# A change to a kernel

A Trainium2 kernel in raw Bass. Each change is traced through the code before it is run; then its result is given, and at the end why.

## The inputs

The reference program's inputs, by name, type and shape:

~~~text
r_dense_t: float32 [512, 256]
ids: int32 [512, 26]
tbl_0: float32 [1000, 64]
tbl_1: float32 [125000, 64]
tbl_2: float32 [1000, 64]
tbl_3: float32 [12500, 64]
tbl_4: float32 [12500, 64]
tbl_5: float32 [12500, 64]
tbl_6: float32 [1000, 64]
tbl_7: float32 [12500, 64]
tbl_8: float32 [1000, 64]
tbl_9: float32 [1250, 64]
tbl_10: float32 [125000, 64]
tbl_11: float32 [1250, 64]
tbl_12: float32 [1250, 64]
tbl_13: float32 [1000, 64]
tbl_14: float32 [1000, 64]
tbl_15: float32 [1250, 64]
tbl_16: float32 [1000, 64]
tbl_17: float32 [1250, 64]
tbl_18: float32 [125000, 64]
tbl_19: float32 [1000, 64]
tbl_20: float32 [1250, 64]
tbl_21: float32 [1000, 64]
tbl_22: float32 [12500, 64]
tbl_23: float32 [1000, 64]
tbl_24: float32 [1000, 64]
tbl_25: float32 [1000, 64]
W_top1: float32 [768, 512]
b_top1: float32 [512]
W_top2: float32 [512, 256]
b_top2: float32 [256]
W_top3: float32 [256, 1]
L0_rec_Wd: float32 [128, 256]
L0_rec_gd: float32 [128]
L0_rec_bd: float32 [128]
L0_rec_Ws: float32 [128, 64]
L0_rec_gs: float32 [128]
L0_rec_bs: float32 [128]
L0_rec_Wsi: float32 [32, 26]
L0_rec_gsi: float32 [32]
L0_rec_bsi: float32 [32]
L0_rec_Wl: float32 [512, 528]
L0_rec_gl: float32 [512]
L0_rec_bl: float32 [512]
~~~

## The kernel

This version passes the check below.

~~~python
from contextlib import ExitStack
import numpy as np
import concourse.bass as bass
from concourse import mybir
ALU = mybir.AluOpType
ACT = mybir.ActivationFunctionType
AX = mybir.AxisListType
F32 = mybir.dt.float32
I32 = mybir.dt.int32
P = 128
VOCAB = [1000, 125000, 1000, 12500, 12500, 12500, 1000, 12500, 1000, 1250, 125000, 1250, 1250, 1000,
         1000, 1250, 1000, 1250, 125000, 1000, 1250, 1000, 12500, 1000, 1000, 1000]
NF = len(VOCAB)
D = 64
EW = 128
PR = 32
B = 512
CHUNKS = B // P
HALF = P // 2
TILES = HALF * NF // P
QUARTERS = 4
QB = HALF // QUARTERS
SLOTS = CHUNKS * QUARTERS
SPAN = 6
MAXD = 512
USED = 384
DENSE = 256
H1 = 512
H2 = 256
KZ = PR * PR // P
KU = USED // P
KD = DENSE // P
EPS = 1e-5
def first_sample(t):
    return P * t // NF
def tiles_of(q):
    end = [-(-(q1 + 1) * QB * NF // P) for q1 in range(QUARTERS)]
    begin = end[q - 1] if q else 0
    return begin, end[q] - begin
def mix_parts(q):
    parts = []
    for t in range(TILES):
        lo = max(q * QB, first_sample(t))
        hi = min((q + 1) * QB, (P * (t + 1) - 1) // NF + 1)
        if lo < hi:
            parts.append((t, lo - first_sample(t), lo - q * QB, hi - lo))
    return parts
PACK = {}
for _name, _width in (("eye", P), ("ws", EW), ("wsi", PR), ("gsi", PR), ("bsi", PR), ("gs", 1), ("gd", 1), ("bd", 1),
                      ("gl", USED // P), ("bl", USED // P), ("b1", H1 // P), ("b2", H2 // P), ("w3", H2 // P)):
    _at = max([end for _, end in PACK.values()], default=0)
    PACK[_name] = (_at, _at + _width)
PACKED = max(end for _, end in PACK.values())
def tower(nc, table, ids, offs, small, mixw, dense_t, wd_t, wl, w1, w2, out):
    with ExitStack() as ctx:
        def sb(name, shape, dt=F32):
            return ctx.enter_context(nc.sbuf_tensor(name, shape, dt))
        def psum(name, shape):
            return ctx.enter_context(nc.psum_tensor(name, shape, F32))
        def sem(name):
            return ctx.enter_context(nc.semaphore(name))
        turn_ps = psum("turn_ps", [P, 512])
        quad_ps = psum("quad_ps", [P, 512])
        mix_ps = psum("mix_ps", [P, 512])
        dots_ps = psum("dots_ps", [P, 512])
        proj_ps = psum("proj_ps", [P, 2, 2, 512])
        o_ps = [turn_ps[:], quad_ps[:], mix_ps[:], proj_ps[:, 0, 0, :]]
        bl_ps = mix_ps
        dense_ps = [proj_ps[:, 1, 0, :], proj_ps[:, 1, 1, :], proj_ps[:, 0, 0, :], proj_ps[:, 0, 1, :]]
        ovar_ps = proj_ps[:, 1, 0, :]
        h1_ps = [dots_ps[:], proj_ps[:, 0, 1, :], proj_ps[:, 1, 1, :], ovar_ps]
        h2_ps = o_ps[0:2]
        y_ps = o_ps[2][0:1, :]
        ids_sb = sb("ids_sb", [P, CHUNKS * TILES * 2], I32)
        offs_sb = sb("offs_sb", [P, CHUNKS * TILES * 2], I32)
        rows_sb = sb("rows_sb", [P, CHUNKS * TILES * 2], I32)
        e_rows = sb("e_rows", [P, TILES, 2 * D])
        e_unit = sb("e_unit", [P, TILES, 2 * D])
        e_cols = sb("e_cols", [P, 2, 4 * P])
        e_prod = sb("e_prod", [P, 4 * 2, D])
        var_n = sb("var_n", [P, 8])
        std_n = sb("std_n", [P, 8])
        rstd_n = sb("rstd_n", [P, 8])
        f_sb = sb("f_sb", [D + 1, 2, 2, 512])
        y_sq = sb("y_sq", [P, 2 * QB, PR])
        var_p = sb("var_p", [P, 2 * QB])
        std_p = sb("std_p", [P, 2 * QB])
        rstd_p = sb("rstd_p", [P, 2 * QB])
        y_a = sb("y_a", [P, 2 * QB, PR])
        y_b = sb("y_b", [P, 2 * QB, PR])
        feats = sb("feats", [P, 2, 2 * QB, PR + 1])
        z_mine = sb("z_mine", [P, CHUNKS, PR, PR])
        z_pairs = sb("z_pairs", [P, CHUNKS, 4, KZ, PR])
        small_sb = sb("small_sb", [P, PACKED])
        eye_sb, ws_sb, wsi_sb, gsi_sb, bsi_sb, gs_sb, gd_sb, bd_sb, gl_sb, bl_sb, b1_sb, b2_sb, w3_sb = (
            small_sb[:, begin:end] for begin, end in PACK.values())
        ones = sb("ones", [P, P])
        eps = sb("eps", [P, 1])
        mixw_sb = sb("mixw_sb", [P, TILES * SPAN, PR])
        mixw_mean = sb("mixw_mean", [P, TILES * SPAN])
        wsi_mean = sb("wsi_mean", [NF, 1])
        wsi_c = sb("wsi_c", [NF, PR])
        ws_mean = sb("ws_mean", [D, 1])
        ws_c = sb("ws_c", [D, EW])
        ws_rows = sb("ws_rows", [EW, 2, D])
        ws_grows = sb("ws_grows", [EW, D])
        gram = sb("gram", [P, P])
        proj_w = sb("proj_w", [D + 1, EW])
        dense_sb = sb("dense_sb", [P, KD, B])
        wd_sb = sb("wd_sb", [P, KD, EW])
        wd_mean = sb("wd_mean", [P, KD])
        wd_c = sb("wd_c", [P, KD, EW])
        x_sq = sb("x_sq", [P, B])
        x_std = sb("x_std", [P, B])
        x_rstd = sb("x_rstd", [P, B])
        x_unit = sb("x_unit", [P, B])
        x_sb = sb("x_sb", [P, B])
        wl_sb = sb("wl_sb", [P, KZ, MAXD])
        wl_mean = sb("wl_mean", [P, KZ])
        w1_sb = sb("w1_sb", [P, KU + KD, H1])
        w1_g = sb("w1_g", [P, KU, H1])
        b1_all = sb("b1_all", [P, H1 // P])
        w2_sb = sb("w2_sb", [P, H1 // P, H2])
        o_sq = sb("o_sq", [P, MAXD // P, B])
        o_std = sb("o_std", [P, B])
        o_rstd = sb("o_rstd", [P, B])
        h1_sum = o_sq
        z_unit = sb("z_unit", [P, KU, B])
        h1_dense = sb("h1_dense", [P, H1 // P, B])
        h1_sb = sb("h1_sb", [P, H1 // P, B])
        h2_sb = sb("h2_sb", [P, H2 // P, B])
        y_out = sb("y_out", [1, B])
        ids_in, small_in, mixw_in, dense_in = sem("ids_in"), sem("small_in"), sem("mixw_in"), sem("dense_in")
        w1_in, wl_in, w2_in, out_done = sem("w1_in"), sem("wl_in"), sem("w2_in"), sem("out_done")
        gathered = [sem(f"gathered{q}") for q in range(QUARTERS)]
        rows_ready = sem("rows_ready")
        consts = sem("consts")
        prep_dve, prep_pe, prep_act = sem("prep_dve"), sem("prep_pe"), sem("prep_act")
        turned, cols_ready, quad_done, var_ready, std_ready, unit_ready = (
            sem(n) for n in ("turned", "cols_ready", "quad_done", "var_ready", "std_ready", "unit_ready"))
        mixed, f_ready, projected, sq_ready, ssq_ready, stdp_ready = (
            sem(n) for n in ("mixed", "f_ready", "projected", "sq_ready", "ssq_ready", "stdp_ready"))
        y_ready, x_placed, dotted, z_saved, z_moved = (
            sem(n) for n in ("y_ready", "x_placed", "dotted", "z_saved", "z_moved"))
        chain = sem("chain")
        prod_done, rstdn_done, rstdp_done, y_unit, y_gained = (
            sem(n) for n in ("prod_done", "rstdn_done", "rstdp_done", "y_unit", "y_gained"))
        o_done, osq_done, ovar_done, ostd_done, zu_done = (
            sem(n) for n in ("o_done", "osq_done", "ovar_done", "ostd_done", "zu_done"))
        bl_done, b1_ready, dense_done, dense_saved, wl_mean_ready, wl_ready, w1_ready, h1_summed = (
            sem(n) for n in ("bl_done", "b1_ready", "dense_done", "dense_saved", "wl_mean_ready", "wl_ready",
                             "w1_ready", "h1_summed"))
        h1_done, h1_ready, h2_done, h2_ready, top_done, y_done = (
            sem(n) for n in ("h1_done", "h1_ready", "h2_done", "h2_ready", "top_done", "y_done"))
        block = ctx.enter_context(nc.Block())
        def slots(eng, stages, extra=()):
            latest = max(late for late, _ in stages)
            extra = dict(extra)
            def slot(chunk, q, s=None):
                for late, stage in stages:
                    if s is None or 0 <= s - late < SLOTS:
                        stage(chunk + (q - late) // QUARTERS, (q - late) % QUARTERS)
                if s in extra:
                    extra[s]()
            peeled = -(-latest // QUARTERS) * QUARTERS
            for s in range(peeled):
                slot(s // QUARTERS, s % QUARTERS, s)
            with eng.Fori(peeled // QUARTERS, CHUNKS) as chunk:
                for q in range(QUARTERS):
                    slot(chunk, q)
            for s in range(SLOTS, SLOTS + latest):
                slot(s // QUARTERS, s % QUARTERS, s)
        def wait(eng, semaphore, count):
            if not isinstance(count, int) or count > 0:
                eng.wait_ge(semaphore, count)
        @block.sync
        def _(sp):
            sp.dma_start(ids_sb[:], ids).then_inc(ids_in, 16)
            sp.dma_start(offs_sb[:], offs).then_inc(ids_in, 16)
            sp.dma_start(small_sb[:], small).then_inc(small_in, 16)
            sp.dma_start(wd_sb[:], wd_t).then_inc(dense_in, 16)
            sp.dma_start(dense_sb[:], dense_t).then_inc(dense_in, 16)
            sp.dma_start(mixw_sb[:], mixw).then_inc(mixw_in, 16)
            sp.dma_start(w1_sb[:], w1).then_inc(w1_in, 16)
            sp.dma_start(wl_sb[:], wl).then_inc(wl_in, 16)
            sp.dma_start(w2_sb[:], w2).then_inc(w2_in, 16)
            with sp.Fori(0, CHUNKS) as chunk:
                sp.wait_ge(z_saved, chunk * QUARTERS + QUARTERS)
                for k in range(4):
                    for c in range(4):
                        sp.dma_start(
                            z_pairs[PR * c:PR * (c + 1), bass.ds(chunk, 1), k, :, :],
                            z_mine[PR * k:PR * (k + 1), bass.ds(chunk, 1), KZ * c:KZ * (c + 1), :],
                        ).then_inc(z_moved, 16)
            sp.wait_ge(y_done, 1)
            sp.dma_start(out, y_out[:]).then_inc(out_done, 16)
            sp.wait_ge(out_done, 16)
        @block.gpsimd
        def _(pool):
            pool.memset(ones[:], 1.0).then_inc(consts, 1)
            pool.memset(eps[:], EPS).then_inc(consts, 1)
            pool.memset(gram[:], 0.0).then_inc(consts, 1)
            pool.wait_ge(rows_ready, 1)
            for chunk in range(CHUNKS):
                for q in range(QUARTERS):
                    wait(pool, unit_ready, QUARTERS * (chunk - 1) + q + 1)
                    t0, nt = tiles_of(q)
                    for t in range(t0, t0 + nt):
                        for ab in range(2):
                            col = (chunk * TILES + t) * 2 + ab
                            pool.indirect_dma_start(
                                out=e_rows[:, t, D * ab:D * (ab + 1)], out_offset=None, in_=table,
                                in_offset=bass.IndirectOffsetOnAxis(ap=rows_sb[:, col:col + 1], axis=0),
                            ).then_inc(gathered[q], 16)
        @block.tensor
        def _(pe):
            pe.wait_ge(small_in, 16)
            pe.wait_ge(consts, 3)
            pe.wait_ge(prep_dve, 2)
            pe.matmul(quad_ps[:, 0:PR], ones[0:NF, :], wsi_c[:], start=True, stop=True).then_inc(prep_pe, 1)
            pe.transpose(turn_ps[:, 0:D], ws_c[:], eye_sb[0:D, 0:D]).then_inc(prep_pe, 1)
            pe.wait_ge(prep_act, 2)
            pe.matmul(mix_ps[:, 0:D], ws_rows[:].rearrange("p a d -> p (a d)"), ws_rows[:, 0, :], start=True,
                      stop=True).then_inc(prep_pe, 1)
            pe.wait_ge(prep_act, 3)
            pe.transpose(dots_ps[0:D, 0:EW], ws_grows[:], eye_sb).then_inc(prep_pe, 1)
            pe.wait_ge(dense_in, 32)
            pe.wait_ge(prep_dve, 3)
            for j in range(KD):
                mm = pe.matmul(proj_ps[:, 0, 0, :], wd_c[:, j, :], dense_sb[:, j, :], start=(j == 0), stop=(j == KD - 1))
            mm.then_inc(prep_pe, 1)
            pe.wait_ge(prep_act, 4)
            pe.matmul(proj_ps[:, 0, 1, :], ones[:], x_sq[:], start=True, stop=True).then_inc(prep_pe, 1)
            pe.wait_ge(prep_act, 7)
            pe.wait_ge(prep_dve, 8)
            def top_dense():
                pe.wait_ge(w1_in, 16)
                for j in range(H1 // P):
                    for c in range(KU):
                        mm = pe.matmul(bl_ps[:, j:j + 1], w1_sb[:, c, P * j:P * (j + 1)], bl_sb[:, c:c + 1],
                                       start=(c == 0), stop=(c == KU - 1))
                mm.then_inc(bl_done, 1)
                for j in range(H1 // P):
                    for c in range(KD):
                        mm = pe.matmul(dense_ps[j], w1_sb[:, KU + c, P * j:P * (j + 1)], dense_sb[:, c, :],
                                       start=(c == 0), stop=(c == KD - 1))
                    mm.then_inc(dense_done, 1)
            def banks_back():
                pe.wait_ge(b1_ready, 1)
                pe.wait_ge(dense_saved, H1 // P)
            def turn(chunk, q):
                t0, nt = tiles_of(q)
                s = chunk * QUARTERS + q
                pe.wait_ge(gathered[q], chunk * (32 * nt) + 32 * nt)
                wait(pe, cols_ready, s)
                for t in range(nt):
                    mm = pe.transpose(turn_ps[:, P * t:P * (t + 1)], e_rows[:, t0 + t, :], eye_sb)
                mm.then_inc(turned, 1)
            def mix(chunk, q):
                s = chunk * QUARTERS + q
                pe.wait_ge(unit_ready, s + 1)
                wait(pe, f_ready, 2 * s)
                for n, (t, lo, at, number) in enumerate(mix_parts(q)):
                    mm = pe.matmul(mix_ps[:, PR * at:PR * (at + number)], e_unit[:, t, :],
                                   mixw_sb[:, SPAN * t + lo:SPAN * t + lo + number, :].rearrange("k b p -> k (b p)"),
                                   start=(n == 0), stop=(n == len(mix_parts(q)) - 1), skip_group_check=True)
                mm.then_inc(mixed, 1)
            def quad(chunk, q):
                _, nt = tiles_of(q)
                s = chunk * QUARTERS + q
                pe.wait_ge(cols_ready, s + 1)
                wait(pe, var_ready, s)
                for t in range(nt):
                    mm = pe.matmul(quad_ps[:, P * t:P * (t + 1)], e_cols[:, q % 2, P * t:P * (t + 1)], gram[:],
                                   start=True, stop=True)
                mm.then_inc(quad_done, 1)
            def dots(chunk, q):
                s = chunk * QUARTERS + q
                pe.wait_ge(y_ready, s + 1)
                pe.wait_ge(x_placed, s + 1)
                wait(pe, z_saved, s)
                for g in range(2 * QB // 4):
                    for k in range(4):
                        f = feats[:, q % 2, 4 * g + k, :]
                        mm = pe.matmul(dots_ps[PR * k:PR * (k + 1), PR * g:PR * (g + 1)], f[:, 1:PR + 1], f[:, 0:PR],
                                       start=True, stop=True)
                mm.then_inc(dotted, 1)
            def project(chunk, q):
                s = chunk * QUARTERS + q
                wait(pe, y_ready, s - 1)
                for ab in range(2):
                    pe.wait_ge(f_ready, 2 * s + ab + 1)
                    pe.matmul(proj_ps[:, q % 2, ab, :], proj_w[:], f_sb[:, q % 2, ab, :], start=True,
                              stop=True).then_inc(projected, 1)
            def chunks_o(j, first, number):
                for c in range(KZ):
                    mm = pe.matmul(o_ps[j][:, P * first:P * (first + number)], wl_sb[:, c, P * j:P * (j + 1)],
                                   z_pairs[:, first:first + number, :, c, :].rearrange("p s k g -> p (s k) g"),
                                   start=(c == 0), stop=(c == KZ - 1))
                return mm
            def early_o(j):
                if j == 0:
                    pe.wait_ge(wl_ready, 1)
                    pe.wait_ge(z_moved, 16 * 16 * (CHUNKS - 1))
                    pe.wait_ge(cols_ready, SLOTS)
                if j == 1:
                    pe.wait_ge(var_ready, SLOTS)
                if j == 2:
                    pe.wait_ge(f_ready, 2 * SLOTS)
                chunks_o(j, 0, CHUNKS - 1)
            slots(pe, [(1, quad), (2, mix), (0, turn), (4, dots), (2, project)],
                  extra=[(0, top_dense), (1, banks_back)] + [(SLOTS + 1 + j, lambda j=j: early_o(j)) for j in range(3)])
            pe.wait_ge(y_unit, SLOTS)
            chunks_o(3, 0, CHUNKS - 1)
            pe.wait_ge(z_moved, 16 * 16 * CHUNKS)
            for j in range(MAXD // P):
                chunks_o(j, CHUNKS - 1, 1).then_inc(o_done, 1)
            for j in range(MAXD // P):
                pe.wait_ge(osq_done, j + 1)
                mm = pe.matmul(ovar_ps, ones[:], o_sq[:, j, :], start=(j == 0), stop=(j == MAXD // P - 1))
            mm.then_inc(ovar_done, 1)
            pe.wait_ge(z_saved, SLOTS)
            pe.wait_ge(w1_ready, 1)
            pe.wait_ge(w2_in, 16)
            for j in range(H1 // P):
                if j == H1 // P - 1:
                    pe.wait_ge(ostd_done, 1)
                for c in range(KU):
                    pe.wait_ge(zu_done, c + 1)
                    mm = pe.matmul(h1_ps[j], w1_g[:, c, P * j:P * (j + 1)], z_unit[:, c, :], start=(c == 0),
                                   stop=(c == KU - 1))
                mm.then_inc(h1_done, 1)
            for c in range(H1 // P):
                pe.wait_ge(h1_ready, c + 1)
                for j in range(H2 // P):
                    mm = pe.matmul(h2_ps[j], w2_sb[:, c, P * j:P * (j + 1)], h1_sb[:, c, :], start=(c == 0),
                                   stop=(c == H1 // P - 1), skip_group_check=True)
                    if c == H1 // P - 1:
                        mm.then_inc(h2_done, 1)
            for c in range(H2 // P):
                pe.wait_ge(h2_ready, c + 1)
                mm = pe.matmul(y_ps, w3_sb[:, c:c + 1], h2_sb[:, c, :], start=(c == 0), stop=(c == H2 // P - 1))
            mm.then_inc(top_done, 1)
        @block.scalar
        def _(act):
            act.wait_ge(small_in, 16)
            act.wait_ge(consts, 3)
            act.wait_ge(prep_pe, 1)
            for half in range(2):
                for ab in range(2):
                    last = act.copy(f_sb[D:D + 1, half, ab, :].rearrange("p (b q) -> p b q", q=PR),
                                    quad_ps[D:D + 1, 0:PR].unsqueeze(1).to_broadcast([1, QB, PR]))
            last.then_inc(prep_act, 1)
            act.wait_ge(prep_pe, 2)
            act.copy(ws_rows[:], turn_ps[:, 0:D].unsqueeze(1).to_broadcast([P, 2, D])).then_inc(prep_act, 1)
            act.activation(ws_grows[:], turn_ps[:, 0:D], ACT.Copy, scale=gs_sb[:, 0:1]).then_inc(prep_act, 1)
            act.wait_ge(prep_pe, 5)
            act.activation(x_sq[:], proj_ps[:, 0, 0, :], ACT.Square).then_inc(prep_act, 1)
            act.wait_ge(prep_pe, 6)
            act.activation(x_std[:], proj_ps[:, 0, 1, :], ACT.Sqrt, bias=eps[:, 0:1], scale=1.0 / EW).then_inc(prep_act, 1)
            act.wait_ge(prep_pe, 3)
            act.copy(gram[0:D, 0:D], mix_ps[0:D, 0:D])
            act.copy(gram[D:P, D:P], mix_ps[D:P, 0:D]).then_inc(prep_act, 1)
            act.wait_ge(prep_pe, 4)
            act.copy(proj_w[D:D + 1, :], ws_sb[D:D + 1, :])
            act.copy(proj_w[0:D, :], dots_ps[0:D, 0:EW]).then_inc(prep_act, 1)
            def square(chunk, q):
                s = chunk * QUARTERS + q
                act.wait_ge(projected, 2 * s + 2)
                wait(act, ssq_ready, s)
                act.activation(y_sq[:].rearrange("p b q -> p (b q)"),
                               proj_ps[:, q % 2, :, :].rearrange("p a n -> p (a n)"), ACT.Square).then_inc(sq_ready, 1)
            def save_cols(chunk, q):
                _, nt = tiles_of(q)
                s = chunk * QUARTERS + q
                act.wait_ge(turned, s + 1)
                wait(act, quad_done, s - 1)
                act.copy(e_cols[:, q % 2, 0:P * nt], turn_ps[:, 0:P * nt]).then_inc(cols_ready, 1)
            def save_f(chunk, q):
                s = chunk * QUARTERS + q
                act.wait_ge(mixed, s + 1)
                wait(act, projected, 2 * s - 2)
                for ab in range(2):
                    act.copy(f_sb[0:D, q % 2, ab, :], mix_ps[D * ab:D * (ab + 1), :]).then_inc(f_ready, 1)
            def root_n(chunk, q):
                s = chunk * QUARTERS + q
                act.wait_ge(var_ready, s + 1)
                act.activation(std_n[:], var_n[:], ACT.Sqrt, bias=eps[:, 0:1], scale=1.0 / EW).then_inc(std_ready, 1)
            def root_p(chunk, q):
                s = chunk * QUARTERS + q
                act.wait_ge(ssq_ready, s + 1)
                act.activation(std_p[:], var_p[:], ACT.Sqrt, bias=eps[:, 0:1], scale=1.0 / PR).then_inc(stdp_ready, 1)
            def place_x(chunk, q):
                s = chunk * QUARTERS + q
                act.wait_ge(prep_dve, 8)
                wait(act, dotted, s - 1)
                x = x_sb[:].rearrange("p (s k q a i) -> p s k q a i", s=CHUNKS, k=4, q=QUARTERS, a=2)
                for ab in range(2):
                    src = x[:, bass.ds(chunk, 1), :, q, ab, :].rearrange("p s k i -> p (s i) k")
                    last = act.copy(feats[:, q % 2, QB * ab:QB * (ab + 1), 0].rearrange("p (i k) -> p i k", k=4), src)
                last.then_inc(x_placed, 1)
            def save_z(chunk, q):
                s = chunk * QUARTERS + q
                act.wait_ge(dotted, s + 1)
                n = 2 * QB // 4
                act.copy(z_mine[:, bass.ds(chunk, 1), :, n * q:n * (q + 1)].rearrange("p s c g -> p (s c) g"),
                         dots_ps[:, 0:PR * n].rearrange("p (g c) -> p c g", c=PR)).then_inc(z_saved, 1)
            def save_dense():
                act.wait_ge(b1_ready, 1)
                for j in range(H1 // P):
                    act.wait_ge(dense_done, j + 1)
                    act.activation(h1_dense[:, j, :], dense_ps[j], ACT.Identity,
                                   bias=b1_all[:, j:j + 1]).then_inc(dense_saved, 1)
            def centre_wl():
                act.wait_ge(wl_mean_ready, 1)
                for c in range(KZ):
                    last = act.activation(wl_sb[:, c, :], wl_sb[:, c, :], ACT.Identity, bias=wl_mean[:, c:c + 1])
                last.then_inc(wl_ready, 1)
            def gain_w1():
                for c in range(KU):
                    last = act.activation(w1_g[:, c, :], w1_sb[:, c, :], ACT.Copy, scale=gl_sb[:, c:c + 1])
                last.then_inc(w1_ready, 1)
            slots(act, [(3, square), (3, root_p), (2, save_f), (1, root_n), (0, save_cols), (3, place_x), (4, save_z)],
                  extra=[(0, save_dense), (2, centre_wl), (3, gain_w1)])
            for j in range(MAXD // P):
                act.wait_ge(o_done, j + 1)
                act.activation(o_sq[:, j, :], o_ps[j], ACT.Square).then_inc(osq_done, 1)
            act.wait_ge(ovar_done, 1)
            act.activation(o_std[:], ovar_ps, ACT.Sqrt, bias=eps[:, 0:1], scale=1.0 / MAXD).then_inc(ostd_done, 1)
            for j in range(H1 // P):
                act.wait_ge(h1_summed, j + 1)
                act.activation(h1_sb[:, j, :], h1_sum[:, j, :], ACT.Relu).then_inc(h1_ready, 1)
            for j in range(H2 // P):
                act.wait_ge(h2_done, j + 1)
                act.activation(h2_sb[:, j, :], h2_ps[j], ACT.Relu, bias=b2_sb[:, j:j + 1]).then_inc(h2_ready, 1)
            act.wait_ge(top_done, 1)
            act.copy(y_out[:], y_ps).then_inc(y_done, 1)
        @block.vector
        def _(dve):
            links = [0]
            def link(instruction):
                links[0] += 1
                instruction.then_inc(chain, 1)
                dve.wait_ge(chain, links[0])
            def centre(out, in_, mean, width):
                link(dve.tensor_reduce(mean, in_, AX.X, ALU.add))
                link(dve.tensor_scalar(mean, mean, 1.0 / width, None, ALU.mult))
                return dve.tensor_tensor(out, in_, mean.unsqueeze(2).to_broadcast(list(in_.shape)), ALU.subtract)
            dve.wait_ge(ids_in, 32)
            dve.tensor_tensor(rows_sb[:], ids_sb[:], offs_sb[:], ALU.add).then_inc(rows_ready, 1)
            dve.wait_ge(small_in, 16)
            centre(ws_c[:].unsqueeze(1), ws_sb[0:D, :].unsqueeze(1), ws_mean[:], EW).then_inc(prep_dve, 1)
            centre(wsi_c[:].unsqueeze(1), wsi_sb[0:NF, :].unsqueeze(1), wsi_mean[:], PR).then_inc(prep_dve, 1)
            dve.wait_ge(dense_in, 32)
            centre(wd_c[:], wd_sb[:], wd_mean[:], EW).then_inc(prep_dve, 1)
            dve.wait_ge(mixw_in, 16)
            centre(mixw_sb[:], mixw_sb[:], mixw_mean[:], PR).then_inc(prep_dve, 1)
            dve.wait_ge(prep_act, 5)
            dve.reciprocal(x_rstd[:], x_std[:]).then_inc(prep_dve, 1)
            dve.wait_ge(prep_dve, 5)
            dve.tensor_tensor(x_unit[:], proj_ps[:, 0, 0, :], x_rstd[:], ALU.mult).then_inc(prep_dve, 1)
            dve.wait_ge(prep_dve, 6)
            dve.tensor_scalar(x_sb[:], x_unit[:], gd_sb[:, 0:1], bd_sb[:, 0:1], ALU.mult, ALU.add).then_inc(prep_dve, 1)
            dve.memset(var_n[:], 1.0).then_inc(prep_dve, 1)
            dve.wait_ge(prep_dve, 8)
            def variance_p(chunk, q):
                s = chunk * QUARTERS + q
                dve.wait_ge(sq_ready, s + 1)
                wait(dve, stdp_ready, s)
                dve.tensor_reduce(var_p[:], y_sq[:], AX.X, ALU.add).then_inc(ssq_ready, 1)
            def variance_n(chunk, q):
                t0, nt = tiles_of(q)
                s = chunk * QUARTERS + q
                dve.wait_ge(quad_done, s + 1)
                wait(dve, std_ready, s)
                dve.wait_ge(gathered[q], chunk * (32 * nt) + 32 * nt)
                dve.tensor_tensor(e_prod[:, 0:2 * nt, :].rearrange("p a d -> p (a d)"), quad_ps[:, 0:P * nt],
                                  e_rows[:, t0:t0 + nt, :].rearrange("p t d -> p (t d)"), ALU.mult).then_inc(prod_done, 1)
                dve.wait_ge(prod_done, s + 1)
                dve.tensor_reduce(var_n[:, 0:2 * nt], e_prod[:, 0:2 * nt, :], AX.X, ALU.add).then_inc(var_ready, 1)
            def norm_p(chunk, q):
                s = chunk * QUARTERS + q
                wide = [P, 2 * QB, PR]
                dve.wait_ge(stdp_ready, s + 1)
                dve.reciprocal(rstd_p[:], std_p[:]).then_inc(rstdp_done, 1)
                dve.wait_ge(rstdp_done, s + 1)
                dve.tensor_tensor(y_a[:], proj_ps[:, q % 2, :, :].rearrange("p a (b q) -> p (a b) q", q=PR),
                                  rstd_p[:].unsqueeze(2).to_broadcast(wide), ALU.mult).then_inc(y_unit, 1)
                dve.wait_ge(y_unit, s + 1)
                dve.tensor_tensor(y_b[:], y_a[:], gsi_sb.unsqueeze(1).to_broadcast(wide), ALU.mult).then_inc(y_gained, 1)
                dve.wait_ge(y_gained, s + 1)
                wait(dve, dotted, s - 1)
                dve.tensor_tensor(feats[:, q % 2, :, 1:PR + 1], y_b[:], bsi_sb.unsqueeze(1).to_broadcast(wide),
                                  ALU.add).then_inc(y_ready, 1)
            def norm_n(chunk, q):
                t0, nt = tiles_of(q)
                s = chunk * QUARTERS + q
                dve.wait_ge(std_ready, s + 1)
                dve.reciprocal(rstd_n[:], std_n[:]).then_inc(rstdn_done, 1)
                dve.wait_ge(rstdn_done, s + 1)
                wait(dve, mixed, s - QUARTERS + 1 + (q < QUARTERS - 1))
                dve.tensor_tensor(e_unit[:, t0:t0 + nt, :].rearrange("p t (a d) -> p (t a) d", d=D),
                                  e_rows[:, t0:t0 + nt, :].rearrange("p t (a d) -> p (t a) d", d=D),
                                  rstd_n[:, 0:2 * nt].unsqueeze(2).to_broadcast([P, 2 * nt, D]),
                                  ALU.mult).then_inc(unit_ready, 1)
            def sum_b1():
                dve.wait_ge(bl_done, 1)
                dve.tensor_tensor(b1_all[:], bl_ps[:, 0:H1 // P], b1_sb, ALU.add).then_inc(b1_ready, 1)
            def mean_wl():
                dve.wait_ge(wl_in, 16)
                link(dve.tensor_reduce(wl_mean[:], wl_sb[:], AX.X, ALU.add))
                dve.tensor_scalar(wl_mean[:], wl_mean[:], -1.0 / MAXD, None, ALU.mult).then_inc(wl_mean_ready, 1)
            slots(dve, [(3, variance_p), (1, variance_n), (3, norm_p), (1, norm_n)],
                  extra=[(0, sum_b1), (1, mean_wl)])
            dve.wait_ge(ostd_done, 1)
            link(dve.reciprocal(o_rstd[:], o_std[:]))
            for c in range(KU):
                dve.wait_ge(o_done, c + 1)
                dve.tensor_tensor(z_unit[:, c, :], o_ps[c], o_rstd[:], ALU.mult).then_inc(zu_done, 1)
            for j in range(H1 // P):
                dve.wait_ge(h1_done, j + 1)
                dve.tensor_tensor(h1_sum[:, j, :], h1_ps[j], h1_dense[:, j, :], ALU.add).then_inc(h1_summed, 1)
def kernel(**inputs):
    import concourse.bacc as bacc
    from concourse.bass_utils import run_bass_kernel_spmd
    a = {k: np.asarray(v) for k, v in inputs.items()}
    def by_partition(m):
        return np.ascontiguousarray(m.reshape(-1, P, m.shape[1]).transpose(1, 0, 2))
    def columns(v):
        return np.ascontiguousarray(v.reshape(-1, P).T)
    order = np.arange(B).reshape(CHUNKS, 2, QUARTERS, QB // 4, 4).transpose(0, 4, 2, 1, 3).reshape(-1)
    small = np.zeros((P, PACKED), np.float32)
    def put(name, v):
        begin, end = PACK[name]
        small[:v.shape[0], begin:end] = v
    put("eye", np.eye(P, dtype=np.float32))
    put("ws", np.concatenate([a["L0_rec_Ws"].T, a["L0_rec_bs"][None]]))
    put("wsi", a["L0_rec_Wsi"].T)
    put("gsi", np.broadcast_to(a["L0_rec_gsi"], (P, PR)))
    put("bsi", np.broadcast_to(a["L0_rec_bsi"], (P, PR)))
    put("gs", columns(a["L0_rec_gs"]))
    put("gd", columns(a["L0_rec_gd"]))
    put("bd", columns(a["L0_rec_bd"]))
    put("gl", columns(a["L0_rec_gl"][:USED]))
    put("bl", columns(a["L0_rec_bl"][:USED]))
    put("b1", columns(a["b_top1"]))
    put("b2", columns(a["b_top2"]))
    put("w3", columns(a["W_top3"][:, 0]))
    row = np.arange(TILES * P).reshape(TILES, P)
    sample, feature = row // NF, row % NF
    starts = np.concatenate([[0], np.cumsum(VOCAB)[:-1]]).astype(np.int32)
    offs = np.broadcast_to(starts[feature].T[:, None, :, None], (P, CHUNKS, TILES, 2)).reshape(P, -1)
    ids = a["ids"].reshape(CHUNKS, 2, TILES, P).transpose(3, 0, 2, 1).reshape(P, -1)
    mixw = np.zeros((P, TILES, SPAN, PR), np.float32)
    for t in range(TILES):
        mixw[np.arange(P), t, sample[t] - first_sample(t)] = a["L0_rec_Wsi"].T[feature[t]]
    wl = np.zeros((4, PR, KZ, MAXD), np.float32)
    for c in range(PR):
        for p in range(c, PR):
            wl[c // KZ, p, c % KZ] = a["L0_rec_Wl"][:, (p + 1) * p // 2 + c]
    w1 = a["W_top1"]
    arrays = {
        "table": np.concatenate([a[f"tbl_{n}"] for n in range(NF)]),
        "ids": np.ascontiguousarray(ids),
        "offs": np.ascontiguousarray(offs),
        "small": small,
        "mixw": mixw.reshape(P, TILES * SPAN, PR),
        "dense_t": by_partition(np.ascontiguousarray(a["r_dense_t"][order].T)),
        "wd_t": by_partition(np.ascontiguousarray(a["L0_rec_Wd"].T)),
        "wl": wl.reshape(P, KZ, MAXD),
        "w1": by_partition(np.concatenate([w1[:USED], w1[MAXD:]])),
        "w2": by_partition(a["W_top2"]),
    }
    nc = bacc.Bacc("TRN2", target_bir_lowering=False, num_devices=1)
    args = [nc.dram_tensor(f"{name}_dram", v.shape, mybir.dt.from_np(v.dtype), kind="ExternalInput").ap()
            for name, v in arrays.items()]
    args.append(nc.dram_tensor("out_dram", (1, B), F32, kind="ExternalOutput").ap())
    tower(nc, *args)
    r = run_bass_kernel_spmd(nc, [{f"{name}_dram": v for name, v in arrays.items()}], core_ids=[0])
    y = np.empty((B, 1), np.float32)
    y[order, 0] = r.results[0]["out_dram"][0]
    return y
~~~

## The check

Each version is built for the chip and then run in the instruction-level simulator with its race detector on. The run must end, and the outputs must be finite and agree with the reference within bounds. A version can fail by a data race, a semaphore race, a deadlock, NaN or inf, wrong values, a read of memory that it has not written, or a refusal by the build. The simulator fills memory that was never written with NaN and refuses most reads of bytes that still belong to an earlier tile.

## Change 1, to the kernel above

~~~diff
--- before.py
+++ after.py
@@ -51,7 +51,7 @@
     _at = max([end for _, end in PACK.values()], default=0)
     PACK[_name] = (_at, _at + _width)
 PACKED = max(end for _, end in PACK.values())
-def tower(nc, table, ids, offs, small, mixw, dense_t, wd_t, wl, w1, w2, out):
+def tower(nc, table, ids, offs, small, row_w, owner, dense_t, wd_t, wl, w1, w2, out):
     with ExitStack() as ctx:
         def sb(name, shape, dt=F32):
             return ctx.enter_context(nc.sbuf_tensor(name, shape, dt))
@@ -65,12 +65,12 @@
         dots_ps = psum("dots_ps", [P, 512])
         proj_ps = psum("proj_ps", [P, 2, 2, 512])
         o_ps = [turn_ps[:], quad_ps[:], mix_ps[:], proj_ps[:, 0, 0, :]]
-        bl_ps = mix_ps
-        dense_ps = [proj_ps[:, 1, 0, :], proj_ps[:, 1, 1, :], proj_ps[:, 0, 0, :], proj_ps[:, 0, 1, :]]
+        bl_ps = dots_ps
+        dense_ps = [proj_ps[:, 1, 0, :], proj_ps[:, 1, 1, :], dots_ps[:], dots_ps[:]]
         ovar_ps = proj_ps[:, 1, 0, :]
-        h1_ps = [dots_ps[:], proj_ps[:, 0, 1, :], proj_ps[:, 1, 1, :], ovar_ps]
-        h2_ps = o_ps[0:2]
-        y_ps = o_ps[2][0:1, :]
+        h1_ps = [dots_ps[:], proj_ps[:, 0, 1, :], proj_ps[:, 1, 1, :], o_ps[0]]
+        h2_ps = o_ps[1:3]
+        y_ps = o_ps[3][0:1, :]
         ids_sb = sb("ids_sb", [P, CHUNKS * TILES * 2], I32)
         offs_sb = sb("offs_sb", [P, CHUNKS * TILES * 2], I32)
         rows_sb = sb("rows_sb", [P, CHUNKS * TILES * 2], I32)
@@ -96,8 +96,10 @@
             small_sb[:, begin:end] for begin, end in PACK.values())
         ones = sb("ones", [P, P])
         eps = sb("eps", [P, 1])
-        mixw_sb = sb("mixw_sb", [P, TILES * SPAN, PR])
-        mixw_mean = sb("mixw_mean", [P, TILES * SPAN])
+        mixw_sb = sb("mixw_sb", [P, TILES, SPAN, PR])
+        row_w_sb = sb("row_w_sb", [P, TILES, PR])
+        row_w_mean = sb("row_w_mean", [P, TILES])
+        owner_sb = sb("owner_sb", [P, TILES, SPAN])
         wsi_mean = sb("wsi_mean", [NF, 1])
         wsi_c = sb("wsi_c", [NF, PR])
         ws_mean = sb("ws_mean", [D, 1])
@@ -125,10 +127,11 @@
         o_std = sb("o_std", [P, B])
         o_rstd = sb("o_rstd", [P, B])
         h1_sum = o_sq
-        z_unit = sb("z_unit", [P, KU, B])
+        o_sb = sb("o_sb", [P, KU, B])
         h1_dense = sb("h1_dense", [P, H1 // P, B])
         h1_sb = sb("h1_sb", [P, H1 // P, B])
         h2_sb = sb("h2_sb", [P, H2 // P, B])
+        h1_unit = h1_sb
         y_out = sb("y_out", [1, B])
         ids_in, small_in, mixw_in, dense_in = sem("ids_in"), sem("small_in"), sem("mixw_in"), sem("dense_in")
         w1_in, wl_in, w2_in, out_done = sem("w1_in"), sem("wl_in"), sem("w2_in"), sem("out_done")
@@ -145,8 +148,9 @@
         chain = sem("chain")
         prod_done, rstdn_done, rstdp_done, y_unit, y_gained = (
             sem(n) for n in ("prod_done", "rstdn_done", "rstdp_done", "y_unit", "y_gained"))
-        o_done, osq_done, ovar_done, ostd_done, zu_done = (
-            sem(n) for n in ("o_done", "osq_done", "ovar_done", "ostd_done", "zu_done"))
+        o_done, osq_done, ovar_done, ostd_done, o_saved, z_by_act, z_by_dve, x_ready = (
+            sem(n) for n in ("o_done", "osq_done", "ovar_done", "ostd_done", "o_saved", "z_by_act", "z_by_dve",
+                             "x_ready"))
         bl_done, b1_ready, dense_done, dense_saved, wl_mean_ready, wl_ready, w1_ready, h1_summed = (
             sem(n) for n in ("bl_done", "b1_ready", "dense_done", "dense_saved", "wl_mean_ready", "wl_ready",
                              "w1_ready", "h1_summed"))
@@ -173,6 +177,12 @@
         def wait(eng, semaphore, count):
             if not isinstance(count, int) or count > 0:
                 eng.wait_ge(semaphore, count)
+        def move_last(copy, blocks):
+            for k, c in blocks:
+                last = copy(z_pairs[PR * c:PR * (c + 1), CHUNKS - 1, k, :, :],
+                            z_mine[PR * k:PR * (k + 1), CHUNKS - 1, KZ * c:KZ * (c + 1), :])
+            return last
+        blocks = [(k, c) for k in range(4) for c in range(4)]
         @block.sync
         def _(sp):
             sp.dma_start(ids_sb[:], ids).then_inc(ids_in, 16)
@@ -180,11 +190,12 @@
             sp.dma_start(small_sb[:], small).then_inc(small_in, 16)
             sp.dma_start(wd_sb[:], wd_t).then_inc(dense_in, 16)
             sp.dma_start(dense_sb[:], dense_t).then_inc(dense_in, 16)
-            sp.dma_start(mixw_sb[:], mixw).then_inc(mixw_in, 16)
+            sp.dma_start(row_w_sb[:], row_w).then_inc(mixw_in, 16)
+            sp.dma_start(owner_sb[:], owner).then_inc(mixw_in, 16)
             sp.dma_start(w1_sb[:], w1).then_inc(w1_in, 16)
             sp.dma_start(wl_sb[:], wl).then_inc(wl_in, 16)
             sp.dma_start(w2_sb[:], w2).then_inc(w2_in, 16)
-            with sp.Fori(0, CHUNKS) as chunk:
+            with sp.Fori(0, CHUNKS - 1) as chunk:
                 sp.wait_ge(z_saved, chunk * QUARTERS + QUARTERS)
                 for k in range(4):
                     for c in range(4):
@@ -229,25 +240,31 @@
             for j in range(KD):
                 mm = pe.matmul(proj_ps[:, 0, 0, :], wd_c[:, j, :], dense_sb[:, j, :], start=(j == 0), stop=(j == KD - 1))
             mm.then_inc(prep_pe, 1)
-            pe.wait_ge(prep_act, 4)
+            pe.wait_ge(prep_act, 6)
             pe.matmul(proj_ps[:, 0, 1, :], ones[:], x_sq[:], start=True, stop=True).then_inc(prep_pe, 1)
-            pe.wait_ge(prep_act, 7)
-            pe.wait_ge(prep_dve, 8)
-            def top_dense():
+            def top_dense(j):
+                for c in range(KD):
+                    mm = pe.matmul(dense_ps[j], w1_sb[:, KU + c, P * j:P * (j + 1)], dense_sb[:, c, :],
+                                   start=(c == 0), stop=(c == KD - 1))
+                mm.then_inc(dense_done, 1)
+            def top_early():
                 pe.wait_ge(w1_in, 16)
                 for j in range(H1 // P):
                     for c in range(KU):
                         mm = pe.matmul(bl_ps[:, j:j + 1], w1_sb[:, c, P * j:P * (j + 1)], bl_sb[:, c:c + 1],
                                        start=(c == 0), stop=(c == KU - 1))
                 mm.then_inc(bl_done, 1)
-                for j in range(H1 // P):
-                    for c in range(KD):
-                        mm = pe.matmul(dense_ps[j], w1_sb[:, KU + c, P * j:P * (j + 1)], dense_sb[:, c, :],
-                                       start=(c == 0), stop=(c == KD - 1))
-                    mm.then_inc(dense_done, 1)
-            def banks_back():
+                top_dense(0)
+                top_dense(1)
+                pe.wait_ge(x_ready, 1)
+            def top_middle():
                 pe.wait_ge(b1_ready, 1)
-                pe.wait_ge(dense_saved, H1 // P)
+                top_dense(2)
+                pe.wait_ge(dense_saved, 2)
+            def top_late():
+                pe.wait_ge(dense_saved, 3)
+                top_dense(3)
+                pe.wait_ge(dense_saved, 4)
             def turn(chunk, q):
                 t0, nt = tiles_of(q)
                 s = chunk * QUARTERS + q
@@ -262,7 +279,7 @@
                 wait(pe, f_ready, 2 * s)
                 for n, (t, lo, at, number) in enumerate(mix_parts(q)):
                     mm = pe.matmul(mix_ps[:, PR * at:PR * (at + number)], e_unit[:, t, :],
-                                   mixw_sb[:, SPAN * t + lo:SPAN * t + lo + number, :].rearrange("k b p -> k (b p)"),
+                                   mixw_sb[:, t, lo:lo + number, :].rearrange("k b p -> k (b p)"),
                                    start=(n == 0), stop=(n == len(mix_parts(q)) - 1), skip_group_check=True)
                 mm.then_inc(mixed, 1)
             def quad(chunk, q):
@@ -309,27 +326,30 @@
                     pe.wait_ge(f_ready, 2 * SLOTS)
                 chunks_o(j, 0, CHUNKS - 1)
             slots(pe, [(1, quad), (2, mix), (0, turn), (4, dots), (2, project)],
-                  extra=[(0, top_dense), (1, banks_back)] + [(SLOTS + 1 + j, lambda j=j: early_o(j)) for j in range(3)])
+                  extra=[(1, top_early), (2, top_middle), (3, top_late)] + [(SLOTS + 1, lambda: early_o(0)), (SLOTS + 2, lambda: early_o(1)),
+                                                                      (SLOTS + 3, lambda: early_o(2))])
             pe.wait_ge(y_unit, SLOTS)
             chunks_o(3, 0, CHUNKS - 1)
-            pe.wait_ge(z_moved, 16 * 16 * CHUNKS)
+            pe.wait_ge(z_by_act, 1)
+            pe.wait_ge(z_by_dve, 1)
             for j in range(MAXD // P):
                 chunks_o(j, CHUNKS - 1, 1).then_inc(o_done, 1)
-            for j in range(MAXD // P):
+            def add_squares(j):
                 pe.wait_ge(osq_done, j + 1)
-                mm = pe.matmul(ovar_ps, ones[:], o_sq[:, j, :], start=(j == 0), stop=(j == MAXD // P - 1))
-            mm.then_inc(ovar_done, 1)
+                return pe.matmul(ovar_ps, ones[:], o_sq[:, j, :], start=(j == 0), stop=(j == MAXD // P - 1))
+            for j in range(MAXD // P - 1):
+                add_squares(j)
             pe.wait_ge(z_saved, SLOTS)
             pe.wait_ge(w1_ready, 1)
             pe.wait_ge(w2_in, 16)
             for j in range(H1 // P):
-                if j == H1 // P - 1:
-                    pe.wait_ge(ostd_done, 1)
                 for c in range(KU):
-                    pe.wait_ge(zu_done, c + 1)
-                    mm = pe.matmul(h1_ps[j], w1_g[:, c, P * j:P * (j + 1)], z_unit[:, c, :], start=(c == 0),
+                    pe.wait_ge(o_saved, c + 1)
+                    mm = pe.matmul(h1_ps[j], w1_g[:, c, P * j:P * (j + 1)], o_sb[:, c, :], start=(c == 0),
                                    stop=(c == KU - 1))
                 mm.then_inc(h1_done, 1)
+                if j == 0:
+                    add_squares(MAXD // P - 1).then_inc(ovar_done, 1)
             for c in range(H1 // P):
                 pe.wait_ge(h1_ready, c + 1)
                 for j in range(H2 // P):
@@ -343,8 +363,9 @@
             mm.then_inc(top_done, 1)
         @block.scalar
         def _(act):
+            act.wait_ge(consts, 3)
+            act.activation(x_std[:, 0:1], eps[:, 0:1], ACT.Sqrt)
             act.wait_ge(small_in, 16)
-            act.wait_ge(consts, 3)
             act.wait_ge(prep_pe, 1)
             for half in range(2):
                 for ab in range(2):
@@ -354,16 +375,16 @@
             act.wait_ge(prep_pe, 2)
             act.copy(ws_rows[:], turn_ps[:, 0:D].unsqueeze(1).to_broadcast([P, 2, D])).then_inc(prep_act, 1)
             act.activation(ws_grows[:], turn_ps[:, 0:D], ACT.Copy, scale=gs_sb[:, 0:1]).then_inc(prep_act, 1)
-            act.wait_ge(prep_pe, 5)
-            act.activation(x_sq[:], proj_ps[:, 0, 0, :], ACT.Square).then_inc(prep_act, 1)
-            act.wait_ge(prep_pe, 6)
-            act.activation(x_std[:], proj_ps[:, 0, 1, :], ACT.Sqrt, bias=eps[:, 0:1], scale=1.0 / EW).then_inc(prep_act, 1)
             act.wait_ge(prep_pe, 3)
             act.copy(gram[0:D, 0:D], mix_ps[0:D, 0:D])
             act.copy(gram[D:P, D:P], mix_ps[D:P, 0:D]).then_inc(prep_act, 1)
             act.wait_ge(prep_pe, 4)
             act.copy(proj_w[D:D + 1, :], ws_sb[D:D + 1, :])
             act.copy(proj_w[0:D, :], dots_ps[0:D, 0:EW]).then_inc(prep_act, 1)
+            act.wait_ge(prep_pe, 5)
+            act.activation(x_sq[:], proj_ps[:, 0, 0, :], ACT.Square).then_inc(prep_act, 1)
+            act.wait_ge(prep_pe, 6)
+            act.activation(x_std[:], proj_ps[:, 0, 1, :], ACT.Sqrt, bias=eps[:, 0:1], scale=1.0 / EW).then_inc(prep_act, 1)
             def square(chunk, q):
                 s = chunk * QUARTERS + q
                 act.wait_ge(projected, 2 * s + 2)
@@ -392,7 +413,7 @@
                 act.activation(std_p[:], var_p[:], ACT.Sqrt, bias=eps[:, 0:1], scale=1.0 / PR).then_inc(stdp_ready, 1)
             def place_x(chunk, q):
                 s = chunk * QUARTERS + q
-                act.wait_ge(prep_dve, 8)
+                act.wait_ge(x_ready, 1)
                 wait(act, dotted, s - 1)
                 x = x_sb[:].rearrange("p (s k q a i) -> p s k q a i", s=CHUNKS, k=4, q=QUARTERS, a=2)
                 for ab in range(2):
@@ -405,9 +426,9 @@
                 n = 2 * QB // 4
                 act.copy(z_mine[:, bass.ds(chunk, 1), :, n * q:n * (q + 1)].rearrange("p s c g -> p (s c) g"),
                          dots_ps[:, 0:PR * n].rearrange("p (g c) -> p c g", c=PR)).then_inc(z_saved, 1)
-            def save_dense():
+            def save_dense(first, number):
                 act.wait_ge(b1_ready, 1)
-                for j in range(H1 // P):
+                for j in range(first, first + number):
                     act.wait_ge(dense_done, j + 1)
                     act.activation(h1_dense[:, j, :], dense_ps[j], ACT.Identity,
                                    bias=b1_all[:, j:j + 1]).then_inc(dense_saved, 1)
@@ -421,10 +442,13 @@
                     last = act.activation(w1_g[:, c, :], w1_sb[:, c, :], ACT.Copy, scale=gl_sb[:, c:c + 1])
                 last.then_inc(w1_ready, 1)
             slots(act, [(3, square), (3, root_p), (2, save_f), (1, root_n), (0, save_cols), (3, place_x), (4, save_z)],
-                  extra=[(0, save_dense), (2, centre_wl), (3, gain_w1)])
+                  extra=[(2, lambda: save_dense(0, 2)), (3, lambda: save_dense(2, 2)), (SLOTS, centre_wl),
+                         (SLOTS + 1, gain_w1)])
+            act.wait_ge(z_saved, SLOTS)
+            move_last(act.copy, blocks[9:]).then_inc(z_by_act, 1)
             for j in range(MAXD // P):
-                act.wait_ge(o_done, j + 1)
-                act.activation(o_sq[:, j, :], o_ps[j], ACT.Square).then_inc(osq_done, 1)
+                act.wait_ge(*((o_saved, j + 1) if j < KU else (o_done, j + 1)))
+                act.activation(o_sq[:, j, :], o_sb[:, j, :] if j < KU else o_ps[j], ACT.Square).then_inc(osq_done, 1)
             act.wait_ge(ovar_done, 1)
             act.activation(o_std[:], ovar_ps, ACT.Sqrt, bias=eps[:, 0:1], scale=1.0 / MAXD).then_inc(ostd_done, 1)
             for j in range(H1 // P):
@@ -453,16 +477,12 @@
             centre(wsi_c[:].unsqueeze(1), wsi_sb[0:NF, :].unsqueeze(1), wsi_mean[:], PR).then_inc(prep_dve, 1)
             dve.wait_ge(dense_in, 32)
             centre(wd_c[:], wd_sb[:], wd_mean[:], EW).then_inc(prep_dve, 1)
-            dve.wait_ge(mixw_in, 16)
-            centre(mixw_sb[:], mixw_sb[:], mixw_mean[:], PR).then_inc(prep_dve, 1)
-            dve.wait_ge(prep_act, 5)
-            dve.reciprocal(x_rstd[:], x_std[:]).then_inc(prep_dve, 1)
-            dve.wait_ge(prep_dve, 5)
-            dve.tensor_tensor(x_unit[:], proj_ps[:, 0, 0, :], x_rstd[:], ALU.mult).then_inc(prep_dve, 1)
-            dve.wait_ge(prep_dve, 6)
-            dve.tensor_scalar(x_sb[:], x_unit[:], gd_sb[:, 0:1], bd_sb[:, 0:1], ALU.mult, ALU.add).then_inc(prep_dve, 1)
-            dve.memset(var_n[:], 1.0).then_inc(prep_dve, 1)
-            dve.wait_ge(prep_dve, 8)
+            dve.memset(var_n[:], 1.0)
+            dve.wait_ge(mixw_in, 32)
+            link(centre(row_w_sb[:], row_w_sb[:], row_w_mean[:], PR))
+            wide = [P, TILES, SPAN, PR]
+            dve.tensor_tensor(mixw_sb[:], row_w_sb[:].unsqueeze(2).to_broadcast(wide),
+                              owner_sb[:].unsqueeze(3).to_broadcast(wide), ALU.mult).then_inc(prep_dve, 1)
             def variance_p(chunk, q):
                 s = chunk * QUARTERS + q
                 dve.wait_ge(sq_ready, s + 1)
@@ -503,7 +523,11 @@
                                   e_rows[:, t0:t0 + nt, :].rearrange("p t (a d) -> p (t a) d", d=D),
                                   rstd_n[:, 0:2 * nt].unsqueeze(2).to_broadcast([P, 2 * nt, D]),
                                   ALU.mult).then_inc(unit_ready, 1)
-            def sum_b1():
+            def finish_x():
+                dve.wait_ge(prep_act, 7)
+                link(dve.reciprocal(x_rstd[:], x_std[:]))
+                link(dve.tensor_tensor(x_unit[:], proj_ps[:, 0, 0, :], x_rstd[:], ALU.mult))
+                dve.tensor_scalar(x_sb[:], x_unit[:], gd_sb[:, 0:1], bd_sb[:, 0:1], ALU.mult, ALU.add).then_inc(x_ready, 1)
                 dve.wait_ge(bl_done, 1)
                 dve.tensor_tensor(b1_all[:], bl_ps[:, 0:H1 // P], b1_sb, ALU.add).then_inc(b1_ready, 1)
             def mean_wl():
@@ -511,15 +535,18 @@
                 link(dve.tensor_reduce(wl_mean[:], wl_sb[:], AX.X, ALU.add))
                 dve.tensor_scalar(wl_mean[:], wl_mean[:], -1.0 / MAXD, None, ALU.mult).then_inc(wl_mean_ready, 1)
             slots(dve, [(3, variance_p), (1, variance_n), (3, norm_p), (1, norm_n)],
-                  extra=[(0, sum_b1), (1, mean_wl)])
+                  extra=[(1, finish_x), (3, mean_wl)])
+            dve.wait_ge(z_saved, SLOTS)
+            move_last(dve.tensor_copy, blocks[:9]).then_inc(z_by_dve, 1)
+            for c in range(KU):
+                dve.wait_ge(o_done, c + 1)
+                dve.tensor_copy(o_sb[:, c, :], o_ps[c]).then_inc(o_saved, 1)
             dve.wait_ge(ostd_done, 1)
             link(dve.reciprocal(o_rstd[:], o_std[:]))
-            for c in range(KU):
-                dve.wait_ge(o_done, c + 1)
-                dve.tensor_tensor(z_unit[:, c, :], o_ps[c], o_rstd[:], ALU.mult).then_inc(zu_done, 1)
             for j in range(H1 // P):
                 dve.wait_ge(h1_done, j + 1)
-                dve.tensor_tensor(h1_sum[:, j, :], h1_ps[j], h1_dense[:, j, :], ALU.add).then_inc(h1_summed, 1)
+                link(dve.tensor_tensor(h1_unit[:, j, :], h1_ps[j], o_rstd[:], ALU.mult))
+                dve.tensor_tensor(h1_sum[:, j, :], h1_unit[:, j, :], h1_dense[:, j, :], ALU.add).then_inc(h1_summed, 1)
 def kernel(**inputs):
     import concourse.bacc as bacc
     from concourse.bass_utils import run_bass_kernel_spmd
@@ -551,9 +578,9 @@
     starts = np.concatenate([[0], np.cumsum(VOCAB)[:-1]]).astype(np.int32)
     offs = np.broadcast_to(starts[feature].T[:, None, :, None], (P, CHUNKS, TILES, 2)).reshape(P, -1)
     ids = a["ids"].reshape(CHUNKS, 2, TILES, P).transpose(3, 0, 2, 1).reshape(P, -1)
-    mixw = np.zeros((P, TILES, SPAN, PR), np.float32)
-    for t in range(TILES):
-        mixw[np.arange(P), t, sample[t] - first_sample(t)] = a["L0_rec_Wsi"].T[feature[t]]
+    row_w = a["L0_rec_Wsi"].T[feature].transpose(1, 0, 2)
+    first = np.array([first_sample(t) for t in range(TILES)])[:, None]
+    owner = ((sample - first)[:, :, None] == np.arange(SPAN)).astype(np.float32).transpose(1, 0, 2)
     wl = np.zeros((4, PR, KZ, MAXD), np.float32)
     for c in range(PR):
         for p in range(c, PR):
@@ -564,7 +591,8 @@
         "ids": np.ascontiguousarray(ids),
         "offs": np.ascontiguousarray(offs),
         "small": small,
-        "mixw": mixw.reshape(P, TILES * SPAN, PR),
+        "row_w": np.ascontiguousarray(row_w),
+        "owner": np.ascontiguousarray(owner),
         "dense_t": by_partition(np.ascontiguousarray(a["r_dense_t"][order].T)),
         "wd_t": by_partition(np.ascontiguousarray(a["L0_rec_Wd"].T)),
         "wl": wl.reshape(P, KZ, MAXD),
~~~

### Trace

1. Hunks in order.
- `mixw` is replaced by `row_w` and `owner`.
- PSUM aliases: `bl_ps = dots_ps`; `dense_ps[2]` and `[3]` are `dots_ps`; `h1_ps[3]` is `turn_ps`; `h2_ps` is `quad_ps`, `mix_ps`; `y_ps` is `proj_ps[:,0,0]`.
- `mixw_sb` becomes 4-D; `row_w_sb`, `row_w_mean`, `owner_sb` and `o_sb` are new; `h1_unit = h1_sb`.
- New semaphores: `o_saved`, `z_by_act`, `z_by_dve`, `x_ready`.
- `move_last` copies the last chunk of `z_mine` to `z_pairs` on ACT and DVE; the SP loop runs 3 chunks.
- PE: the `x_sq` wait becomes `prep_act` 6; `pe.wait_ge(prep_act, 7)` and `pe.wait_ge(prep_dve, 8)` are removed; `top_dense` is split over slots 1, 2, 3; the tail is reordered.
- ACT: a new Sqrt into `x_std[:, 0:1]`; preparation reordered; `save_dense` at slots 2, 3; `centre_wl` and `gain_w1` at 16, 17.
- DVE: `var_n` memset without increment; `mixw_sb` built on chip; `dve.wait_ge(prep_dve, 8)` removed; `finish_x` at slot 1; normalisation moves after the h1 matmul.
- Host: `row_w` [128,13,32], `owner` [128,13,6].

2. `prep_act` numbering: f_sb row 1, ws_rows 2, ws_grows 3, gram 4, proj_w 5, x_sq 6, x_std 7. PE waits 2, 3 and 6, and `finish_x` waits 7; these match. The wait for 6 also puts the ACT reads of `turn_ps`, `quad_ps`, `mix_ps` and `dots_ps` before PE's slot 0. `proj_w[D:D+1]` and `gram[0:D,0:D]` carry no increment, exactly as the unchanged lines stand, and are followed by incrementing copies.

3. Is the new `act.activation(x_std[:, 0:1], eps[:, 0:1], ACT.Sqrt)` ordered with the later write of `x_std[:]`? It reads `eps` after `consts` 3. It has no increment. The later write is behind `act.wait_ge(prep_pe, 6)`, which follows PE's wait on `prep_act` 6, raised by later ACT instructions. The Trainium skill, page "PSUM — Partial Sum Buffer", states that the ScalarE, VectorE and GpSimdE queues are strict FIFO. That is an order of issue. The chain through PE holds if an increment also covers earlier instructions of its engine, which is how `last.then_inc` is used throughout. Low risk.

4. Who orders `mixw_sb` before `mix`? The write ends in `.then_inc(prep_dve, 1)`, value 4. PE now waits only for `prep_dve` 2 and 3, so nobody waits for 4. `mix(s=0)` waits `unit_ready` 1, raised by `norm_n` on DVE. Before it, DVE has waited `prod_done` 1 and `rstdn_done` 1, both increments of later DVE instructions. The order rests on the same cover as step 3 and is likely closed, but the explicit wait is gone.

5. Who orders `dve.memset(var_n[:], 1.0)`? `root_n` reads all 8 columns; `tiles_of(0)` gives end[0] = ceil(416/128) = 4, so nt = 4, then 3, 3, 3. The memset is followed by the `link` waits in `centre`, so a later DVE increment is awaited before `tensor_reduce(var_n…)`. Closed under the same reading.

6. `proj_ps` in slots 1 to 3. `latest` = 4, so slots 0 to 3 are peeled and the extras run there. `project(s=0)` runs at slot 2 and writes `proj_ps[:,0,*]`. `top_early` ends with `pe.wait_ge(x_ready, 1)`, after the DVE read of `[0,0]` and, through `prep_act` 7, the ACT read of `[0,1]`. `project(s=1)` at slot 3 writes `[1,*]`; `top_middle` waits `dense_saved` 2 first. Closed. DVE reads bank `[0,0]` only after `prep_act` 7, so there is no collision with the ACT Square.

7. `dots_ps` in slots 1 to 4. The bl matmuls come after `prep_act` 6 (proj_w read is 5). `top_dense(2)` waits `b1_ready` 1, `top_dense(3)` waits `dense_saved` 3, and `dense_saved` 4 precedes `dots(s=0)` at slot 4. The data order is closed.

8. Can those waits be met?
- PE slot 1: `quad(0)` needs `cols_ready` 1 (ACT slot 0, after `prep_pe` 6). Met.
- `x_ready`: DVE slot 1 needs `quad_done` 1, `std_ready` 1 (ACT slot 1 `root_n`), then `finish_x`. Met; `bl_done` is raised before PE's wait.
- PE slot 2: `quad(1)`, `mix(0)`, `turn(2)`, `project(0)` (needs `f_ready` 2 from ACT slot 2 `save_f`), then `dense_saved` 2. ACT slot 2 runs `save_f(0)`, `root_n(1)` (DVE slot 2, `quad_done` 2), `save_cols(2)` (`turned` 3), then `save_dense(0, 2)`. Met.
- PE slot 3: `quad(2)`, `mix(1)`, `turn(3)`, `project(1)`, then `dense_saved` 3. ACT slot 3 runs `square(0)`, `root_p(0)`, `save_f(1)`, `root_n(2)`, `save_cols(3)`, and `place_x(0)` (`x_ready` 1, `dotted` −1 skipped). All need only PE work ahead of `top_late`. `turn(3)` needs `gathered[3]`, with no `unit_ready` wait in chunk 0. `save_dense(2, 2)` then alternates with PE: 3, `dense_done` 4, 4.
No cycle.

9. `chain` count: `link` calls sit only in unrolled code (preparation, slots 1, 3, tail), none inside `Fori`. `mixw_in` has two DMAs and the wait is 32, the full total. `z_moved` ends at 768, equal to the wait in `early_o(0)`.

10. Late extras. Trailing slots are 16 to 19. `centre_wl` (16) and `gain_w1` (17) run. `gain_w1` reads `w1_sb`, known loaded through `dense_done`. `early_o(0)` follows slot 17 and needs `z_saved` 12, which is `save_z(11)` at ACT slot 15. `wl_ready` comes at slot 16. Met.

11. `move_last`. The source starts at partition 32k, the destination at 32c, 32 partitions each, one input. The Trainium skill, page "VectorE: DVE Perf Modes", restricts differing quadrants for two SBUF inputs and models an output quadrant apart from the input. The kernel's `save_f` reads partitions 64 to 127 into 0 to 63 on ACT. A refusal is therefore unlikely. The 16 blocks are disjoint, and both engines wait `z_saved` 16. PE waits `z_by_act` and `z_by_dve`.

12. Tail banks. DVE copies `o_ps[0..2]`; ACT squares `o_sb` after `o_saved`, and reads only `o_ps[3]` from PSUM.
- `ovar_ps` `[1,0]` and `h1_ps[2]` `[1,1]` were last read by `norm_p(15)`, and `y_unit` 16 is awaited.
- `h1_ps[3]` = `turn_ps` follows `o_saved` 1.
- The ovar group stays open across the `h1_ps[0]` group in another bank, so its written bits are untouched.
- `h2_ps` follow `o_saved` 3.
- `y_ps` follows `osq_done` 4.

13. Aliases. `h1_sum[:, j]` overwrites `o_sq` after `ostd_done`, which follows `ovar_done` and so all PE reads. `h1_sb[:, j]` is written by DVE, read under `link`, then overwritten by ACT after `h1_summed` j+1. Closed.

14. Values. `o_rstd` varies per column and is equal on all partitions, so it commutes with the matmul over partitions. Centring `row_w` and then masking by `owner` equals centring the masked rows. The 4-D broadcast operands have three free dims and start at partition 0. SBUF grows by 1664 + 52 + 312 − 312 bytes per partition; the sum is about 202 KiB against roughly 208 KiB.

15. No fault is certain. The possible ones rank as follows: a race report on `mixw_sb`, `var_n` or `x_std`, which now lack a direct wait; a refusal of the quadrant-shifted copies; SBUF space. The riskiest new access is PE's read of `mixw_sb`, closed by `pe.wait_ge(unit_ready, s + 1)` behind later DVE increments. The forecast is a pass.

Verdict before the run: it passes the check (chance of passing: 66 in 100).

### Result

The version passed the check.

## Why change 1 passed

A near version failed with a data race:

~~~text
PsumBankConflict: PSUM bank conflict (core 0): Activation READ(turn_ps) and the earlier DVE READ(turn_ps) both use PSUM bank 0, partitions 0-31, and nothing orders them: the earlier instruction is DVE instruction #175 and engine Activation is only synchronized with DVE instructions through #174.
Prior Instruction I-1861 : DVE TensorCopy wait:S[o_done]>=1 out=[dt.float32@o_sb_set:[[1536, 128], [1, 512]]] in=[dt.float32@turn_ps_set:[[512, 128], [1, 512]]]  update:S[o_saved]++1
[cut]
~~~

From that version to this one:

~~~diff
--- before.py
+++ after.py
@@ -448,6 +448,6 @@
             move_last(act.copy, blocks[9:]).then_inc(z_by_act, 1)
             for j in range(MAXD // P):
-                act.wait_ge(o_done, j + 1)
-                act.activation(o_sq[:, j, :], o_ps[j], ACT.Square).then_inc(osq_done, 1)
+                act.wait_ge(*((o_saved, j + 1) if j < KU else (o_done, j + 1)))
+                act.activation(o_sq[:, j, :], o_sb[:, j, :] if j < KU else o_ps[j], ACT.Square).then_inc(osq_done, 1)
             act.wait_ge(ovar_done, 1)
             act.activation(o_std[:], ovar_ps, ACT.Sqrt, bias=eps[:, 0:1], scale=1.0 / MAXD).then_inc(ostd_done, 1)
~~~

The tightest place is the new tail. The change adds `dve.tensor_copy(o_sb[:, c, :], o_ps[c])` behind `dve.wait_ge(o_done, c + 1)`, so DVE now reads `turn_ps`, `quad_ps` and `mix_ps` as soon as each product lands. The old ACT Square read the same banks behind the same `o_done` count. In the earlier kernel the DVE read came only after `dve.wait_ge(ostd_done, 1)`, which follows all four squares. That order is gone.

The rule comes from the Trainium skill, page "PSUM — Partial Sum Buffer": two engines may not touch one bank and quadrant at once, reads against reads included. The message applies it. In the near version both engines waited only on `o_done`, and it reports Activation READ(turn_ps) against I-1861, the DVE TensorCopy into `o_sb` that raises `o_saved`, on bank 0, partitions 0-31, with nothing ordering them.

The passing version closes this with `act.wait_ge(*((o_saved, j + 1) if j < KU else (o_done, j + 1)))` and the source `o_sb[:, j, :] if j < KU else o_ps[j]`. For j = 0, 1, 2 ACT reads SBUF after the copy has completed. For j = 3 it reads `proj_ps[:, 0, 0, :]`, which DVE does not copy, since KU = 3. A chip run is not shown (not run).

The trace in hindsight. Step 14 is false in one figure: the `sb` tensors of this version add up to 193,588 bytes per partition, about 189 KiB before padding, not about 202 KiB; its conclusion that they fit stands. No other step is found false. Step 12 decided it: "ACT squares `o_sb` after `o_saved`, and reads only `o_ps[3]` from PSUM". It did not state the read-against-read bank rule, and step 15 named `mixw_sb` rather than this line as the riskiest access. Steps 3 to 5 rested on a guess that an increment covers earlier instructions of its engine; step 11 on a guess about the builder; step 14 gave about 202 KiB without an itemised sum. The pass settles these for the checker: no race on `mixw_sb`, `var_n` or `x_std`, no refusal of the quadrant-shifted copies, enough SBUF. It settles nothing about the chip.

To carry over. When a change adds a second engine's read of a PSUM bank and quadrant, check that the two readers are ordered against each other, not only against the matmul: two waits on the same producer semaphore leave a read-against-read bank conflict there. Where an old wait ordered them indirectly, check whether the change moved the read ahead of it.
